# A change to a kernel

A Trainium2 kernel in raw Bass. Each change is traced through the code before it is run; then its result is given, and at the end why.

## The inputs

From the reference program:

~~~python
kernel_name = 'mk_decoder_postln_d1_seqx_r4_9c2466'
~~~

The reference program's inputs, by name, type and shape:

~~~text
x: float32 [4, 512, 512]
ctx_1024: float32 [4, 512, 256]
L0_attn_Wq: float32 [512, 512]
L0_attn_bq: float32 [512]
L0_attn_Wk: float32 [512, 512]
L0_attn_bk: float32 [512]
L0_attn_Wv: float32 [512, 512]
L0_attn_bv: float32 [512]
L0_attn_Wo: float32 [512, 512]
L0_attn_bo: float32 [512]
L0_xattn_Wq: float32 [128, 256]
L0_xattn_bq: float32 [128]
L0_xattn_Wk: float32 [128, 256]
L0_xattn_bk: float32 [128]
L0_ffn_w_gate: float32 [2048, 512]
L0_ffn_w_up: float32 [2048, 512]
L0_ffn_w_down: float32 [512, 2048]
~~~

## The kernel

This version passes the check below. Parts that the changes do not touch are left out, as marked.

~~~python
from contextlib import ExitStack
import numpy as np
import concourse.bass as bass
from concourse import mybir
F32 = mybir.dt.float32
F32R = mybir.dt.float32r
ALU = mybir.AluOpType
ACT = mybir.ActivationFunctionType
AX = mybir.AxisListType
P = 128
B, S, E = 4, 512, 512
H, D = 16, 32
CTX, DK = 256, 128
HID = 2048
ST = S // P
KT = E // P
CT = CTX // P
G = H // 4
TILES = 16
SLOTS = G * TILES
PROBS = 4
HT = HID // P
EPS = 1e-5
# ... lines 24 to 30 stand in the diff
NH = PAIRS * HT
NR = 2
ROTATE, ADD, SPLIT_QK = 1, 3, 5
AV, RECIPS, NORMALIZE, SPLIT_O = 20, 21, 25, 26
# ... lines 35 to 42 stand in the diff
         (("t", 3), 250, (4,), 2), (("a", 3), 252, (4,), 1)]
CHAINS = ("m0:0 c2:3 c3:4 m1:1 AV r15:0 t4:5 t5:6 m2:7 e4:3 e5:4 m3:0 e6:1 e7:2 c4:5 c5:6 t6:7 t7:3 a4:4 a5:0 o12:1 a6:2 a7:5 o13:6 "
          "e8:7 e9:3 o14:4 e10:0 e11:1 m4:2 o15:5 t8:6 t9:7 a8:3 a9:4 m5:0 u0:1 u1:2 c6:5 c7:6 a10:7 a11:3 t10:4 t11:0 m6:1 "
          "u2:2 u3:5 e12:6 e13:7 m7:3 e14:4 e15:0 m8:1 u4:2 u5:5 t12:6 t13:7 t14:3 t15:4 u6:0 a12:1 a13:2 m9:5 u7:6 u8:7 "
          "a14:3 a15:4 m10:0 u9:1 u10:2 u11:5 m11:6 u12:7 u13:2 m12:3 m13:4 m14:0 m15:1")
LENGTHS = {"c": 6, "e": 3, "t": 2, "a": 2, "u": 2, "r": 2, "m": 12, "o": 12}
FIRST_PAIR = ([("X2", n) for n in range(ST)] + [("T", 0), ("T", 1), ("B22", 0), ("T", 2), ("T", 3), ("B22", 1)] +
              [("T", n) for n in range(4, 2 * ST)])
HOPS = {"c": ((1, 2, 3), (1, 4, 8)), "t": ((1, 2), (1, 4)), "a": ((1, 2), (1, 4)), "u": ((1, 2), (1, 4)),
        "e": ((1, 2, 3), (1, 5, 10)), "m": ((1, 2, 3), (1, 9, 15)), "o": ((1, 2, 3, 5), (1, 1, 9, 15)), "r": ((1,), (1,))}
OPERANDS = {"A11": 0, "A12": 1, "A22": 2, "S1": 3, "S2": 4, "S3": 5, "S4": 6}
PRODUCTS = {"p1": ("A11", "B11"), "p2": ("A12", "B21"), "p3": ("S4", "B22"), "p4": ("A22", "T4"),
            "p5": ("S1", "T1"), "p6": ("S2", "T2"), "p7": ("S3", "T3")}
ORDER = ("p1", "p6", "p7", "p2", "p5", "p4", "p3")
SECOND_PAIR = [(name, half) for name in ("B11", "T2", "T3", "B21", "T1", "T4", "B22") for half in range(2)]
TURN = HT - 1
ROOTS = {h: (2 * ST + 2 * (h - 2), 2 * ST + 2 * (h - 2) + 1) for h in range(2, 2 + ST)}
NORMS = {h + 1: tiles for h, tiles in ROOTS.items()}
# ... lines 61 to 69 left out
def pj_bank(key, start):
    return {"q": 0, "k": 1, "r": 1, "b": 1}.get(key[0], start % TILES // 12)
def in_bank(n):
    return 0 < n
def units():
    out = []
    for n in range(GROUPS):
        out.append((("q", n), TILES * n - 29, (3, 3, 3, 3)))
        out.append((("k", n), TILES * n - 24, (4, 4, 4)))
        out.append((("r", n), TILES * n + RECIPS, (4,)))
    out.append((("b", 0), 15, (1, 1, 1, 1)))
    for b in range(B):
        for s in range(ST):
            if b or s < 2:
                out.append((("v", ST * b + s), TILES * G * b - 21 + (0, 4, 16, 20)[s], (3, 3, 3, 3)))
            out.append((("o", ST * b + s), TILES * G * b + (75, 79, 91, 95)[s], (3, 3, 3, 3)))
# ... lines 86 to 112 left out
def turned(n, u, k):
    late = (6 if k < SPLIT_QK else 4) if (n, u) == (1, 1) else 0
    return ENDS["qk"[u], n] + k + late
# ... lines 116 to 120 left out
def program(nc, ctx, d, out):
    def sb(name, shape, dt=F32, on=ctx):
        return on.enter_context(nc.sbuf_tensor(name, shape, dt))
    def sem(name):
        return ctx.enter_context(nc.semaphore(name))
    ident, mhalf, pbias = sb("ident", [P, P]), sb("mhalf", [P, 1]), sb("pbias", [P, 2])
    emax, nemax, esum, erec = (sb(n, [P, KT]) for n in ("emax", "nemax", "esum", "erec"))
    stats2, mv2, veps2, rstd2 = ([sb(f"{n}2", [P, 2 * ST, w])] for n, w in (("stats", 6), ("mv", 2), ("veps", 1), ("rstd", 1)))
    with ExitStack() as first:
        wv_hi, wv_lo = (sb(n, [P, KT, E], F32R, first) for n in ("wv_hi", "wv_lo"))
        x_raw = sb("x_raw", [P, 2, S], F32, first)
        w_hi, w_lo = (sb(n, [P, G, 2, KT, P], F32R, first) for n in ("w_hi", "w_lo"))
        xT_hi, xT_lo = (sb(n, [P, KT, S], F32R, first) for n in ("xT_hi", "xT_lo"))
        vg0 = sb("vg0", [P, ST, E], F32, first)
        cos, sin = sb("cos", [P, S], F32, first), sb("sin", [P, S], F32, first)
        raw, swp = sb("raw", [P, 2, S], F32, first), sb("swp", [P, S], F32, first)
        qk_hi = sb("qk_hi", [P, 2, S], F32R, first)
        ks0, qs0 = sb("ks0", [P, 4, S], F32R, first), sb("qs0", [P, 4, S], F32R, first)
        qs1, ks1 = sb("qs1", [P, 4, S], F32R, first), sb("ks1", [P, 4, S], F32R, first)
        prob, pT = sb("prob", [P, PROBS, S], F32, first), sb("pT", [P, 4, 10 * P], F32, first)
# ... lines 141 to 143 left out
        oT_hi, oT_lo = sb("oT_hi", [P, G, S], F32R, first), sb("oT_lo", [P, G, S], F32R, first)
        o, rb = sb("heads", [P, S], F32, first), sb("rb", [P, ST, 4, D], F32, first)
        mask, bo = sb("mask", [P, S], F32, first), sb("bo", [P, E], F32, first)
        nmax, rsum, rrec = sb("nmax", [P, 2, TILES], F32, first), sb("rsum", [P, 2, ST, 4], F32, first), sb("rrec", [P, TILES], F32, first)
        bcol = sb("bcol", [P, 3 * G], F32, first)
        stats, mv = sb("stats", [P, ST, 6], F32, first), sb("mv", [P, ST, 2], F32, first)
        rstd, veps, nmr = (sb(n, [P, ST], F32, first) for n in ("rstd", "veps", "nmr"))
    vg, qs, ks = [vg0, vg1], [qs0, qs1], [ks0, ks1]
    def cross_set(on, m):
        raw = sb(f"c_raw{m}", [P, CT, S], F32, on)
        with ExitStack() as early:
            hi, lo = sb(f"c_hi{m}", [P, CT, S], F32R, early), sb(f"c_lo{m}", [P, CT, S], F32R, early)
        e = sb(f"e{m}", [P, KT, S], F32, on)
        qk = [sb(f"{n}{m}", [P, 2, S], F32R, on) for n in ("cqk_hi", "cqk_lo")]
        x1T, att = ([sb(f"{n}_{part}{m}", [P, KT, S], F32R, on) for part in ("hi", "lo")] for n in ("x1T", "att"))
        return raw, (hi, lo), e, qk, x1T, att
# ... lines 160 to 165 left out
    t3_next, p1 = sb("t3_next", [P, ST, 2 * P]), sb("p1", [P, S])
    u2, u3, th, half, gated, gated_b = (sb(n, [P, S]) for n in ("u2", "u3", "th", "half", "gated", "gated_b"))
# ... lines 168 to 172 left out
    gates = [[sb(f"g_hi{n}", [P, 4, S], F32R), sb(f"g_lo{n}", [P, 4, S], F32R)] for n in range(2)]
    xb.append(sb("xb3", [P, ST, E]))
    x2T, x3T, t12T, t34T = ([sb(f"{n}_{m}", [P, k, S], F32R) for m in ("hi", "lo")]
# ... lines 176 to 181 left out
    wop_hi, wop_lo = [wop_hi0, wop_hi1], [wop_lo0, wop_lo1]
    wanted = {"B11": (x2T, 0), "B21": (x2T, 2), "B22": (x3T, 0), "T1": (t12T, 0), "T2": (t12T, 2), "T3": (t34T, 0), "T4": (t34T, 2)}
    fresh = {"B11": (xb[2], 0), "B21": (xb[2], 2), "B22": (xb[3], 2), "T1": (tsum[0], 0), "T2": (tsum[1], 0),
             "T3": (t3_next, 0), "T4": (tsum[1], 0)}
    flat = pT[:].rearrange("p h n -> p (h n)")
    stage = {0: flat[:, 0:2 * KT * P], 1: flat[:, 6 * KT * P:8 * KT * P], 2: flat[:, 8 * KT * P:10 * KT * P],
             3: res[:].rearrange("p s e -> p (s e)")[:, 0:2 * KT * P], "v": flat[:, 2 * KT * P:6 * KT * P],
             "o": vg1[:].rearrange("p s e -> p (s e)")}
    pj = ctx.enter_context(nc.psum_tensor("pj", [P, 2, S], F32))
    with ExitStack() as first:
        ps = first.enter_context(nc.psum_tensor("ps", [P, 2, S], F32))
        pa, pb, pc, pv = (first.enter_context(nc.psum_tensor(n, [P, S], F32)) for n in ("pa", "pb", "pc", "pv"))
    pg, pu = ctx.enter_context(nc.psum_tensor("pg", [P, S], F32)), ctx.enter_context(nc.psum_tensor("pu", [P, S], F32))
# ... lines 195 to 201 stand in the diff
    w0_in = [sem(f"w0_in{u}") for u in range(2)]
    w_in = {n: sem(f"w_in_{n}") for n in (1, 2, 3, "v", "o")}
    w_hi_done = {n: sem(f"w_hi_done_{n}") for n in (0, 1, 2, 3, "v", "o")}
    w_lo_done = {n: sem(f"w_lo_done_{n}") for n in (0, 1, 2, 3, "v", "o")}
    x0_in = [sem(f"x0_in{k}") for k in range(KT)]
    x_in = [sem(f"x_in{n}") for n in range(2)]
    xhi_done, xlo_done = sem("xhi_done"), sem("xlo_done")
    pj_full = [sem(f"pj_full{n}") for n in range(8)]
# ... lines 210 to 218 stand in the diff
    rec_done, rb_done, av_done, o_done = (sem(f"{n}_done") for n in ("rec", "rb", "av", "o"))
    r_done = sem("r_done")
    ohi_done, olo_done = sem("ohi_done"), sem("olo_done")
    res_in, res_done = sem("res_in"), sem("res_done")
    z_done, stats_done, mv_done, veps_done, rstd_done, x1_done = (
        sem(f"{n}_done") for n in ("z", "stats", "mv", "veps", "rstd", "x1"))
    x1_stored, nmr_done, spread_done, bo_done = (sem(n) for n in ("x1_stored", "nmr_done", "spread_done", "bo_done"))
    mhalf_done = sem("mhalf_done")
    p_in, p_hi_done, p_lo_done = sem("p_in"), sem("p_hi_done"), sem("p_lo_done")
    c_in, x1_in = [sem(f"c_in{n}") for n in range(2)], [sem(f"x1_in{b}") for b in range(B)]
    chi_done, clo_done = sem("chi_done"), sem("clo_done")
    cqk_moved, cqkhi_done, cqklo_done = (sem(f"cqk{n}") for n in ("_moved", "hi_done", "lo_done"))
    emax_done, nemax_done, e_done, erec_done, att_done = (
        sem(n) for n in ("emax_done", "nemax_done", "e_done", "erec_done", "att_done"))
# ... lines 233 to 250 left out
    def pair_bank(h, name):
        return six[(len(ORDER) * h + ORDER.index(name)) % 6]
    def pair_gated(h, b):
        return [g[:, 2 * (h % 2) + b, :] for g in gates[h // 2 % 2]]
    def pair_down(h):
        return [w[:, h % 2, :] for w in downs[h // 2 % 2]]
    def made(h, name):
        return len(ORDER) * h + ORDER.index(name) + 1
    def twice(h, b):
        return 2 * h + b + 1
    def buffers_free(eng, h):
        if h >= 4:
            eng.wait_ge(part_full, 2 * ST * (h // 2 - 1))
# ... lines 264 to 269 stand in the diff
    def first_pair(n):
        what, s = FIRST_PAIR[n]
        if what == "X2":
            return [v[:, :, s * P:(s + 1) * P] for v in x2T], KT
        if what == "B22":
            return [v[:, :, 2 * s * P:2 * (s + 1) * P] for v in x3T], 2
        return [v[:, :, s // 2 * P:(s // 2 + 1) * P] for v in (t12T, t34T)[s % 2]], KT
    def second_pair(n):
        name, side = SECOND_PAIR[n]
        held, k = wanted[name]
        return [v[:, k:k + 2, 2 * side * P:2 * (side + 1) * P] for v in held]
    def emptied(eng, key):
        kind, n = key
        if kind in "qk" and in_bank(n):
            eng.wait_ge(sin_done, 2 * n + "qk".index(kind) + 1)
            return
        done = {"q": raw_done[0], "k": raw_done[1], "v": v_done, "b": bo_done, "r": r_done, "o": z_done,
                "c": cqk_moved, "e": e_done, "t": t1lo_done, "a": alo_done, "m": z2_done[0], "u": t2lo_done}[kind]
        eng.wait_ge(done, n + 1)
    def o_slot(n):
        return TILES * n + (SPLIT_O if n % G or n < G else SPLIT_O + 10)
    block = ctx.enter_context(nc.Block())
    @block.sync
    def _(sp):
        def load_w(n):
            src = {"v": d["w_v"], "o": d["wo"]}[n] if n in ("v", "o") else d["w_qk"][n * P:(n + 1) * P, :]
            sp.dma_start(stage[n], src).then_inc(w_in[n], 16)
        def load_x(n):
# ... lines 298 to 328 stand in the diff
                sp.wait_ge(xlo_done, B * KT)
                sp.dma_start(p_raw[:], d["w_ctx"]).then_inc(p_in, 16)
# ... lines 331 to 337 stand in the diff
        def features(b):
            sp.wait_ge(x1_stored, 16 * (b + 1))
            if b == 0:
                full(sp, ("k", GROUPS - 1))
            elif b == 1:
# ... lines 343 to 349 stand in the diff
        def weights(h):
            if h == 0:
                full(sp, ("c", 2 * B - 1))
            elif h == 1:
                full(sp, ("a", 3 * KT - 1))
                sp.wait_ge(cqklo_done, 2 * (B - 1))
            else:
                sp.wait_ge(woplo_done, 4 * (h - 1))
                sp.wait_ge(dnlo_done, h - 1)
            j = h % HT
            sp.dma_start(f_raw[h % NR][:], d["w_ffn"][j * P:(j + 1) * P, :]).then_inc(raw_in[h % NR], 16)
# ... lines 361 to 378 stand in the diff
                sp.dma_start(prob[:, k, :], d["xT"][k * P:(k + 1) * P, :]).then_inc(x0_in[k], 16)
        load_w("v")
# ... lines 381 to 403 stand in the diff
                load_x(KT * (b + 1) + LOAD_X.index(at))
            if t >= 0 and b < B and at == 45:
                if b:
                    sp.wait_ge(x1_stored, 16 * b)
                else:
                    sp.wait_ge(w_lo_done[3], 1)
                sp.dma_start(res[:], d["x"][b * P:(b + 1) * P, :]).then_inc(res_in, 16)
            for n in range(B):
                if t == LOAD_X1[n]:
                    features(n)
                if t == LOAD_CONTEXT[n]:
                    context(n)
            for h in range(4):
# ... lines 417 to 441 left out
    def _(pe):
        def products(key):
            kind, n = key
            if kind in "qk":
                u = "qk".index(kind)
                return [(w[:, n % G, u, k, :], x[:, k, :]) for k in range(KT)
# ... lines 448 to 470 left out
            if kind in "ta":
                of = xb[n // ST] if kind == "t" else e_of[n // ST % 2]
                return [(of[:, n % ST, k * P:(k + 1) * P], ident[:]) for k in range(KT)]
            if kind == "u":
                what, s = FIRST_PAIR[n]
                if what == "X2":
                    return [(xb[0][:, s, k * P:(k + 1) * P], ident[:]) for k in range(KT)]
                if what == "B22":
                    return [(xb[1][:, r, k * P:(k + 1) * P], ident[:]) for k in (2, 3) for r in (2 * s, 2 * s + 1)]
                sums = tsum[s // 2 % 2][:].rearrange("p o m -> p (o m)")
                return [(sums[:, (4 * (s % 2) + k) * P:(4 * (s % 2) + k + 1) * P], ident[:]) for k in range(4)]
            return [(rb[:, s, :, :].rearrange("p r d -> p (r d)"), ident[:]) for s in range(ST)]
        def inputs(key, i):
            kind, n = key
            if kind in "qkv":
                of = n // G if kind in "qk" else n // ST
                if i % 3 == 0:
                    pe.wait_ge(xhi_done, KT * of + i // 3 + 1)
                if i % 3 == 2:
                    pe.wait_ge(xlo_done, KT * of + i // 3 + 1)
            if kind in "qk" and i < 2 and n < G:
                pe.wait_ge((w_hi_done, w_lo_done)[i][n], 1 if n else "qk".index(kind) + 1)
            if kind == "v" and i % 3 < 2 and n == 0:
                pe.wait_ge((w_hi_done, w_lo_done)[i % 3]["v"], i // 3 + 1)
            if kind == "o" and i % 3 == 0:
                pe.wait_ge(w_hi_done["o"], i // 3 + 1)
                pe.wait_ge(w_lo_done["o"], i // 3 + 1)
                pe.wait_ge(ohi_done, G * (n // ST) + i // 3 + 1)
# ... lines 499 to 505 stand in the diff
                    pe.wait_ge(w_in["o"], 16)
                if kind == "c":
                    pe.wait_ge(p_lo_done, 1)
                    pe.wait_ge(clo_done, n // 2 + 1)
                if kind == "e":
                    pe.wait_ge(cqkhi_done, 2 * (n // KT) + 2)
                    pe.wait_ge(cqklo_done, 2 * (n // KT) + 2)
                if kind == "t":
                    pe.wait_ge(x1_in[n // ST], 16)
                if kind == "a":
                    pe.wait_ge(att_done, n + 1)
                if kind == "m":
# ... lines 518 to 527 left out
        def unit(key, first, count):
            at, index = PLACE[key]
            pairs = products(key)
            for i in range(first, first + count):
                if i == 0 and index:
                    emptied(pe, BANKS[at][index - 1])
                if i == 0 and at == 2:
                    pe.wait_ge(o_done, min((STARTS[key] - AV) // TILES + 1, GROUPS))
                if i == 0 and at in (3, 4) and index == 0:
                    pe.wait_ge(max_done, SCORES)
                if i == 0 and at in (5, 6, 7) and index == 0:
                    pe.wait_ge((a_moved, b_moved, c_moved)[at - 5], GROUPS * ST)
                inputs(key, i)
                if key[0] in "rtau":
                    mm = pe.transpose(over[at][:, i * P:(i + 1) * P], *pairs[i])
                else:
                    mm = pe.matmul(over[at], *pairs[i], start=i == 0, stop=i == len(pairs) - 1)
            if first + count == len(pairs):
                mm.then_inc(pj_full[at], 1)
# ... lines 547 to 557 stand in the diff
            pe.matmul(ps[:, t % 2, 0:w], qs[n % 2][:, r, s * P:(s + 1) * P], ks[n % 2][:, r, 0:w],
                      start=True, stop=True).then_inc(s_done, 1)
# ... lines 560 to 566 stand in the diff
            for k in range(s + 1):
                dst = (pb, pc, pb, pa)[s]
                c = (k if s else 3) * P
                mm = pe.transpose(dst[:, c:c + P], prob[:, t % PROBS, k * P:(k + 1) * P], ident[:])
            mm.then_inc(t_done, 1)
        def weighted(n):
            for moved in (a_moved, b_moved, c_moved):
                pe.wait_ge(moved, 4 * n + 4)
            pe.wait_ge(v_done, ST * (n // G) + ST)
            if n:
                pe.wait_ge(o_done, n)
            for key in BANKS[2]:
                if 0 < TILES * n + AV - STARTS[key] < TILES:
                    emptied(pe, key)
            for k, s, count, at in WEIGHTED:
                for r in range(4):
                    c = n % G * P + D * r
                    mm = pe.matmul(pv[D * r:D * r + D, s * P:(s + count) * P], vg[n // G % 2][:, k, c:c + D],
                                   pT[:, r, at * P:(at + count) * P], start=(k == 0), stop=(k == s + count - 1),
                                   tile_position=(0, D * r))
            mm.then_inc(av_done, 1)
        def three(dst, n, stationary, moving, first=True, final=True):
            for part, (a, c) in enumerate(((0, 0), (1, 0), (0, 1))):
                for k in range(n):
                    mm = pe.matmul(dst, stationary(k)[a], moving(k)[c], start=(first and part == 0 and k == 0),
                                   stop=(final and part == 2 and k == n - 1))
            return mm
        for t in range(BEGIN, END):
# ... lines 595 to 601 left out
            for n in range(GROUPS):
                if t == (TILES * n + AV if n < GROUPS - 1 else LAST_AV):
# ... lines 604 to 653 left out
        def renewed(n):
# ... lines 655 to 665 left out
            for j in range(4):
                mm = pe.transpose(pd[:, 2 + n % 2, j * P:(j + 1) * P], blocks[j], ident[:])
            mm.then_inc(t2_full, 1)
        def part(c, b, s, dst, first=True, final=True):
            cols = slice(s * P, (s + 1) * P)
            return three(dst, 2, lambda j: [g[:, cols] for g in pair_gated(2 * c + j, b)],
# ... lines 672 to 722 left out
    def _(act):
# ... lines 724 to 729 left out
        def split_x(n):
            k = n % KT
            if n < KT:
                act.wait_ge(x0_in[k], 16)
                act.copy(xT_hi[:, k, :], prob[:, k, :]).then_inc(xhi_done, 1)
            else:
                if k == 0:
                    full(act, ("k", n - 1))
                act.wait_ge(x_in[n % 2], 16 * ((n - KT) // 2 + 1))
                act.copy(xT_hi[:, k, :], x_raw[:, n % 2, :]).then_inc(xhi_done, 1)
        def project(key):
            kind, n = key
            src = over[PLACE[key][0]]
            full(act, key)
            if kind == "v":
# ... lines 745 to 754 stand in the diff
                act.activation(raw[:, u, :], src, ACT.Identity, bias=bcol[:, c:c + 1]).then_inc(raw_done[u], 1)
        def split_qk(n, u):
            act.wait_ge(rot_done, 2 * n + u + 1)
            act.copy(qk_hi[:, u, :], raw[:, u, :]).then_inc(qkhi_done, 1)
        def exp(t):
            n, i, s = t // TILES, t % TILES, ROW[t % ST]
            w = (s + 1) * P
            act.wait_ge(max_done, t + 1)
            act.activation(prob[:, t % PROBS, 0:w], prob[:, t % PROBS, 0:w], ACT.Exp, bias=nmax[:, n % 2, i:i + 1], scale=-1.0,
                           accum_out=rsum[:, n % 2, s, i // ST:i // ST + 1]).then_inc(exp_done, 1)
        def move_a(h):
            if h >= 4:
                act.wait_ge(av_done, h // 4)
# ... lines 768 to 770 left out
        def move_r(n):
            full(act, ("r", n))
# ... lines 773 to 779 left out
        def context_half(b):
# ... lines 781 to 783 left out
            if b >= 2:
                full(act, ("a", KT * (b - 1) - 1))
            act.wait_ge(c_in[b % 2], 16 * (b // 2 + 1))
            act.copy(c_parts[b % 2][0][:].rearrange("p k s -> p (k s)"), c_raw[b % 2][:].rearrange("p k s -> p (k s)")).then_inc(chi_done, 1)
        def context_move(n):
            full(act, ("c", n))
# ... lines 790 to 799 left out
        def t_half(kind, n):
            full(act, (kind, n))
            hi, done = {"t": (x1T[n // ST % 2][0], t1hi_done), "a": (att[n // KT % 2][0], ahi_done)}[kind]
            act.copy(hi[:, :, n % ST * P:(n % ST + 1) * P], over[PLACE[kind, n][0]].rearrange("p (k m) -> p k m", m=P)).then_inc(done, 1)
        def pair_input(n):
            full(act, ("u", n))
# ... lines 806 to 820 left out
        def basic_operands(h):
# ... lines 822 to 825 left out
            if h == 0:
                full(act, ("a", 3 * KT - 1))
            if h == 1:
                full(act, ("m", 3 * ST - 1))
# ... lines 830 to 834 left out
        def pair_rows(h):
            if h < 2:
                full(act, ("a", B * KT - 1))
# ... lines 838 to 897 left out
        for t in range(BEGIN, END):
# ... lines 899 to 902 left out
            for n in range(GROUPS):
                if t == hop(("r", n), 0):
                    move_r(n)
            for key, start, counts, _ in UNITS:
                if key[0] in "qkv" and t == ENDS[key]:
                    project(key)
            for n in range(GROUPS):
                for u in range(2):
                    if t == turned(n, u, SPLIT_QK):
# ... lines 912 to 921 left out
            b, at = t // (TILES * G), t % (TILES * G)
            if t >= 0 and b < B - 1 and at in SPLIT_X:
                split_x(KT * (b + 1) + SPLIT_X.index(at))
# ... lines 925 to 953 left out
    def _(dve):
        def split_w(n):
            dve.wait_ge(w_hi_done[n], 1)
            hi, lo = (w[:, n, :, :, :].rearrange("p a k m -> p (a k m)") for w in (w_hi, w_lo))
            dve.tensor_tensor(lo, stage[n], hi.bitcast(F32), ALU.subtract).then_inc(w_lo_done[n], 1)
# ... lines 959 to 962 left out
        def first_add(u):
            dve.wait_ge(cos_done, u + 1)
            dve.wait_ge(sin_done, u + 1)
            dve.tensor_tensor(raw[:, u, :], raw[:, u, :], swapped(0, u), ALU.add).then_inc(rot_done, 1)
# ... lines 967 to 969 left out
        def swapped(n, u):
            return over[PLACE["qk"[u], n][0]] if n else (pa, pb)[u][:]
        def swap(n, u):
            dve.wait_ge(raw_done[u], n + 1)
            dve.stream_shuffle(swapped(n, u), raw[:, u, :], SWAP).then_inc(swap_done, 1)
        def times_sin(n, u):
            if n:
                dve.wait_ge(rot_done, 2 * n + u)
            dve.wait_ge(swap_done, 2 * n + u + 1)
            dve.tensor_tensor(swp[:] if n else swapped(0, u), swapped(n, u), sin[:], ALU.mult).then_inc(sin_done, 1)
        def row_max(t):
            n, i, s = t // TILES, t % TILES, ROW[t % ST]
            w = (s + 1) * P
            dve.wait_ge(s_done, t + 1)
# ... lines 984 to 990 stand in the diff
        def move_b(h):
            if h >= 4:
                dve.wait_ge(av_done, h // 4)
            dve.wait_ge(t_done, ST * h + 3)
            dve.tensor_copy(pT[:, h % 4, 0:8 * P].rearrange("p (k u m) -> p u k m", u=2, m=P)[:, 0, :, :],
                            pb[:].rearrange("p (k m) -> p k m", m=P)).then_inc(b_moved, 1)
        def move_c(h):
            dve.wait_ge(t_done, ST * h + 4)
            dve.tensor_copy(pT[:, h % 4, 8 * P:10 * P], pc[:, 0:2 * P]).then_inc(c_moved, 1)
        def spread_bias():
            dve.wait_ge(const_in, 48)
            dve.tensor_copy(rb[:].rearrange("p g r d -> p g (r d)"),
# ... lines 1003 to 1009 stand in the diff
            dve.reciprocal(rrec[:], rsum[:, n % 2, :, :].rearrange("p s r -> p (s r)")).then_inc(rec_done, 1)
            dve.wait_ge(rec_done, n + 1)
            dve.tensor_copy(rb[:], rrec[:].rearrange("p (s r) -> p s r", r=4).unsqueeze(3)
                            .to_broadcast([P, ST, 4, D])).then_inc(rb_done, 1)
        def normalize(n):
            dve.wait_ge(av_done, n + 1)
            dve.wait_ge(r_done, n + 1)
            dve.tensor_tensor(o[:], pv[:], o[:], ALU.mult).then_inc(o_done, 1)
        def summed(n):
            if n % ST == 0:
                dve.wait_ge(res_done, n + ST)
            full(dve, ("o", n))
# ... lines 1022 to 1028 left out
        def energy_max(n):
            i = n % KT
            full(dve, ("e", n))
# ... lines 1032 to 1042 left out
        def t_half(kind, n):
            (hi, lo), hi_done, done = {"t": (x1T[n // ST % 2], t1hi_done, t1lo_done), "a": (att[n // KT % 2], ahi_done, alo_done)}[kind]
            cols = slice(n % ST * P, (n % ST + 1) * P)
            dve.wait_ge(hi_done, n + 1)
            dve.tensor_tensor(lo[:, :, cols], over[PLACE[kind, n][0]].rearrange("p (k m) -> p k m", m=P),
                              hi[:, :, cols].bitcast(F32), ALU.subtract).then_inc(done, 1)
        def pair_input(n):
            (hi, lo), k = first_pair(n)
# ... lines 1051 to 1053 left out
            dve.tensor_tensor(lo, over[PLACE["u", n][0]].rearrange("p (k m) -> p k m", k=k), hi.bitcast(F32),
                              ALU.subtract).then_inc(t2lo_done, 1)
        def renewed(n):
            hi, lo = second_pair(n)
            dve.wait_ge(t2hi_done, len(FIRST_PAIR) + n + 1)
            dve.tensor_tensor(lo, pd[:, 2 + n % 2, :].rearrange("p (k m) -> p k m", k=2), hi.bitcast(F32),
                              ALU.subtract).then_inc(t2lo_done, 1)
        def mixed(n):
            tile = xb[n // ST][:, n % ST, :]
            full(dve, ("m", n))
# ... lines 1064 to 1082 left out
        def pair_rows(h):
            dve.wait_ge(dnhi_done, h + 1)
            hi, lo = pair_down(h)
            dve.tensor_tensor(lo, f_raw[h % NR][:, 2 * KT * P:], hi.bitcast(F32), ALU.subtract).then_inc(dnlo_done, 1)
# ... lines 1087 to 1099 left out
        def pair_rest(h):
            dve.wait_ge(ghi_done, twice(h, 1))
            hi, lo = pair_gated(h, 1)
            dve.tensor_tensor(lo, gated_b[:], hi.bitcast(F32), ALU.subtract).then_inc(glo_b_done, 1)
        def pair_step(h):
# ... lines 1105 to 1138 left out
            dve.scalar_tensor_tensor(half[:], th[:], 1.0, pair_bank(h, "p2"), ALU.add, ALU.mult).then_inc(gate_read, 1)
# ... lines 1140 to 1155 left out
            dve.scalar_tensor_tensor(gated[:], half[:], 0.5, pair_bank(h, "p4"), ALU.mult, ALU.mult).then_inc(gated_done, 1)
# ... lines 1157 to 1172 left out
            dve.scalar_tensor_tensor(half[:], th[:], 1.0, pair_bank(h, "p3"), ALU.add, ALU.mult).then_inc(gate_read, 1)
# ... lines 1174 to 1177 left out
            dve.scalar_tensor_tensor(gated_b[:], half[:], 0.5, pair_bank(h, "p5"), ALU.mult, ALU.mult).then_inc(gated_done, 1)
# ... lines 1179 to 1193 left out
        for t in range(BEGIN, END):
# ... lines 1195 to 1200 left out
            if t >= AV and (t - AV) % TILES == 0 and (t - AV) // TILES < GROUPS:
                recips((t - AV) // TILES)
            for n in range(GROUPS):
                for u in range(2):
                    if n and t == turned(n, u, ROTATE):
                        swap(n, u)
                    if n and t == turned(n, u, ROTATE + 1):
# ... lines 1208 to 1215 left out
            for n in range(GROUPS):
                if t == (TILES * n + NORMALIZE if n < GROUPS - 1 else hop(("r", n), 0) + 3):
# ... lines 1218 to 1255 left out
    def _(pool):
        def times_cos(n, u):
            pool.wait_ge(swap_done, 2 * n + u + 1)
            pool.tensor_tensor(raw[:, u, :], raw[:, u, :], cos[:], ALU.mult).then_inc(cos_done, 1)
        def add(n, u):
            pool.wait_ge(cos_done, 2 * n + u + 1)
            pool.wait_ge(sin_done, 2 * n + u + 1)
            pool.tensor_tensor(raw[:, u, :], raw[:, u, :], swp[:], ALU.add).then_inc(rot_done, 1)
        def split_qk(n, u):
            pool.wait_ge(qkhi_done, 2 * n + u + 1)
            pool.tensor_tensor(raw[:, u, :].bitcast(F32R), raw[:, u, :], qk_hi[:, u, :].bitcast(F32),
                               ALU.subtract).then_inc(qklo_done, 1)
        def split_o(n):
            g = n % G
            pool.wait_ge(o_done, n + 1)
            if n >= G and g == 0:
                full(pool, ("o", ST * (n // G) - 1))
# ... lines 1273 to 1279 left out
        def split_w(n, k):
# ... lines 1281 to 1284 left out
            else:
                hi, lo = (w[:, n, :, :, :].rearrange("p a k m -> p (a k m)") for w in (w_hi, w_lo))
                pool.tensor_tensor(lo, stage[n], hi.bitcast(F32), ALU.subtract).then_inc(w_lo_done[n], 1)
        def residual(b):
# ... lines 1289 to 1291 left out
            for s in range(ST):
                pool.tensor_tensor(res[:, s, :], res[:, s, :], bo[:], ALU.add).then_inc(res_done, 1)
# ... lines 1294 to 1301 left out
        def context_rest(b):
# ... lines 1303 to 1306 left out
            if b == 1:
                pool.wait_ge(s_done, TILES * (GROUPS - 1))
            pool.wait_ge(chi_done, b + 1)
            hi, lo = c_parts[b % 2]
            pool.tensor_tensor(lo[:].rearrange("p k s -> p (k s)"), c_raw[b % 2][:].rearrange("p k s -> p (k s)"),
                               hi[:].rearrange("p k s -> p (k s)").bitcast(F32), ALU.subtract).then_inc(clo_done, 1)
        def context_query(n):
            hi, lo = cqk[n // 2 % 2]
            pool.wait_ge(cqkhi_done, n + 1)
            pool.tensor_tensor(lo[:, n % 2, :], c_raw[n // 2 % 2][:, n % 2, :], hi[:, n % 2, :].bitcast(F32),
# ... lines 1317 to 1339 left out
        def sums(s):
# ... lines 1341 to 1344 left out
            if s >= 2:
                full(pool, ("u", FIRST_PAIR.index(("T", 2 * (s - 2) + 1))))
# ... lines 1347 to 1352 left out
        def next_sums(k):
# ... lines 1354 to 1357 left out
            for s in range(ST):
# ... lines 1359 to 1362 left out
                dst, a, c = ((tsum[0][:, s, :], low3, low2), (t3_next[:, s, :], high3, low3),
                             (tsum[1][:, s, :], high3, tsum[0][:, s, :]), (tsum[1][:, s, :], tsum[1][:, s, :], high2))[k]
                pool.tensor_tensor(dst, a, c, ALU.subtract).then_inc(tnext_done, 1)
        def weight_sums(h):
# ... lines 1367 to 1372 left out
            else:
                full(pool, ("e", B * KT - 1))
# ... lines 1375 to 1380 left out
        def operands(h):
            raw_w = f_raw[h % NR]
            hi, lo = wop_hi[h % 2][:].bitcast(F32), wop_lo[h % 2]
            pool.wait_ge(wophi_done, 3 * h + 1)
            if h >= 2:
                pool.wait_ge(product_done, made(h - 2, "p3"))
            pool.tensor_tensor(lo[:, 0:2, :], raw_w[:, 0:4 * P].rearrange("p (o m) -> p o m", o=2), hi[:, 0:2, :],
                               ALU.subtract).then_inc(woplo_done, 1)
            pool.wait_ge(wophi_done, 3 * h + 2)
            pool.tensor_tensor(lo[:, 2, :], raw_w[:, 6 * P:8 * P], hi[:, 2, :], ALU.subtract).then_inc(woplo_done, 1)
            pool.wait_ge(wophi_done, 3 * h + 3)
            for k in (0, 2):
                pool.tensor_tensor(lo[:, 3 + k:5 + k, :], wsum[:, k:k + 2, :], hi[:, 3 + k:5 + k, :],
                                   ALU.subtract).then_inc(woplo_done, 1)
        def pair_rest(h, b):
            pool.wait_ge(ghi_done, twice(h, b))
# ... lines 1397 to 1402 stand in the diff
            for n in range(B * ST):
                if t == hop(("o", n), 2):
                    root1(n)
            for n in range(GROUPS):
                for u in range(2):
                    if t == turned(n, u, ROTATE):
                        times_cos(n, u)
                    if n and t == turned(n, u, ADD):
                        add(n, u)
                    if t == turned(n, u, SPLIT_QK) + (n == 0):
                        split_qk(n, u)
                if t == (o_slot(n) if n < GROUPS - 1 else hop(("r", n), 0) + 7):
                    split_o(n)
            b, at = t // (TILES * G), t % (TILES * G)
            if t >= 0 and b < B - 1 and at in SPLIT_X:
                split_x(KT * (b + 1) + SPLIT_X.index(at))
# ... lines 1419 to 1453 left out
                    root(n)
            if TURN - 3 <= h < TURN:
                next_sums(h - TURN + 3)
            if h in (HT + 2, HT + 3):
                for s in range(ST):
                    last_root(ST * (h - HT - 2) + s)
        pair_rest(NH - 1, 1)
        for n in range(2 * ST):
            last_root(2 * ST + n)
def layouts(a):
    def tiles(w):
        return w.reshape(-1, P, w.shape[1]).transpose(1, 0, 2)
    pos = np.arange(S, dtype=np.float32)
# ... lines 1467 to 1485 stand in the diff
        "cT": a["ctx_1024"].reshape(B, S, CT, P).transpose(0, 3, 2, 1).reshape(B * P, CT * S),
        "w_ctx": np.stack([tiles(a[f"L0_xattn_W{n}"].T) for n in "qk"]).transpose(1, 0, 2, 3).reshape(P, 2 * CT * DK),
        "bctx": np.stack([a["L0_xattn_bq"], a["L0_xattn_bk"]]).T,
        "w_ffn": np.concatenate(
            [w.reshape(HT, P, KT, P).transpose(0, 3, 2, 1).reshape(HT, P, KT * P)
             for w in (a["L0_ffn_w_gate"], a["L0_ffn_w_up"])] +
            [a["L0_ffn_w_down"].T.reshape(HT, P, E)], axis=2).reshape(HT * P, 2 * KT * P + E),
    }
def kernel(**inputs):
    import concourse.bacc as bacc
    from concourse.bass_utils import run_bass_kernel_spmd
    nc = bacc.Bacc("TRN2", target_bir_lowering=False, num_devices=1)
    arrays, d = {}, {}
    for name, a in layouts({k: np.asarray(v) for k, v in inputs.items()}).items():
        a = np.ascontiguousarray(a)
        arrays[f"in_{name}"] = a
        d[name] = nc.dram_tensor(f"in_{name}", a.shape, F32, kind="ExternalInput").ap()
    out = nc.dram_tensor("out", (B * P, ST * E), F32, kind="ExternalOutput").ap()
    decoder_layer(nc, d, out)
    got = run_bass_kernel_spmd(nc, [arrays], core_ids=[0]).results[0]["out"]
    return got.reshape(B, P, ST, E).transpose(0, 2, 1, 3).reshape(B, S, E)
~~~

## The check

Each version is built for the chip and then run in the instruction-level simulator with its race detector on. The run must end, and the outputs must be finite and agree with the reference within bounds. A version can fail by a data race, a semaphore race, a deadlock, NaN or inf, wrong values, a read of memory that it has not written, or a refusal by the build. The simulator fills memory that was never written with NaN and refuses most reads of bytes that still belong to an earlier tile.

## Change 1, to the kernel above

~~~diff
--- before.py
+++ after.py
@@ -24,7 +24,7 @@
 MASKED = -1e30
 LAG = 3
 ROW = (3, 2, 0, 1)
-SWAP = [i ^ 1 for i in range(32)]
+SWAP = [i ^ 4 for i in range(32)]
 GROUPS = B * G
 SCORES = GROUPS * TILES
 PAIRS = B // 2
@@ -35,8 +35,8 @@
 BEGIN = -29
 SPLIT_W = {(1, 0): (-22, -20), (2, 0): (-11, -11), (3, 0): (17, 17)}
 SPLIT_LATE = {("o", 0): 18, ("o", 1): 20, ("o", 2): 22, ("o", 3): 24}
-LOAD_X = (10, 11, 30, 32)
-SPLIT_X = (29, 31, 34, 36)
+LOAD_X = (10, 11, 30, 31)
+SPLIT_X = (29, 30, 33, 35)
 CROSS = [(("c", 0), 224, (6,), 0), (("c", 1), 228, (6,), 0), (("t", 0), 232, (4,), 1), (("e", 0), 234, (3,), 0),
          (("t", 1), 235, (4,), 2), (("e", 1), 236, (3,), 1), (("e", 2), 239, (3,), 0), (("t", 2), 239, (4,), 2),
          (("e", 3), 241, (3,), 1), (("a", 0), 243, (4,), 0), (("a", 1), 247, (4,), 0), (("a", 2), 248, (4,), 1),
@@ -195,7 +195,7 @@
     pd = ctx.enter_context(nc.psum_tensor("pd", [P, ST, E], F32))
     over = [pj[:, 0, :], pj[:, 1, :], pv[:], ps[:, 0, :], ps[:, 1, :], pa[:], pb[:], pc[:]]
     six = [pg[:], pu[:], pj[:, 0, :], pj[:, 1, :], pd[:, 0, :], pd[:, 1, :]]
-    scratch = nc.dram_tensor("qk_scratch", (GROUPS * 4 * P, S), F32, kind="Internal").ap()
+    scratch = nc.dram_tensor("qk_scratch", (4 * P, S), F32, kind="Internal").ap()
     x1_dram = nc.dram_tensor("x1_scratch", (B * P, ST * E), F32, kind="Internal").ap()
     WEIGHTED = [(0, 0, 1, 6), (0, 1, 1, 8), (1, 1, 1, 9), (0, 2, 2, 0), (1, 2, 2, 2), (2, 2, 2, 4), (3, 3, 1, 7)]
     const_in, late_in = sem("const_in"), sem("late_in")
@@ -210,9 +210,10 @@
     raw_done = [sem(f"raw_done{u}") for u in range(2)]
     swap_done, sin_done, cos_done, rot_done = (sem(f"{n}_done") for n in ("swap", "sin", "cos", "rot"))
     qkhi_done, qklo_done = sem("qkhi_done"), sem("qklo_done")
+    q_stacked, k_stacked = ([sem(f"{u}_stacked{n}") for n in range(2)] for u in "qk")
     stored = [sem(f"stored{u}") for u in range(2)]
-    stacked = [sem(f"stacked{u}") for u in range(2)]
-    first_q, first_k = [sem(f"first_q{r}") for r in range(2)], [sem(f"first_k{r}") for r in range(4)]
+    bo_in, mask_done = sem("bo_in"), sem("mask_done")
+    first_q, first_k = [sem(f"first_q{r}") for r in range(2)], [sem(f"first_k{r}") for r in range(3)]
     v_done = sem("v_done")
     s_done, max_done, exp_done, t_done = (sem(f"{n}_done") for n in ("s", "max", "exp", "t"))
     a_moved, b_moved, c_moved = (sem(f"{n}_moved") for n in "abc")
@@ -264,6 +265,12 @@
     def tail_bank(n):
         return (pair_bank(NH - 1, "p2"), pair_bank(NH - 1, "p4"), pair_bank(NH - 1, "p3"), pair_bank(NH - 1, "p5"),
                 pd[:, 2, :], pd[:, 3, :], pair_bank(NH - 1, "p6"), pair_bank(NH - 1, "p7"))[n]
+    def sources_free(eng, u, n):
+        if n == 1:
+            eng.wait_ge((first_q, first_k)[u][0], 64)
+            eng.wait_ge(stored[u], 32)
+        else:
+            eng.wait_ge((q_stacked, k_stacked)[u][(n - 1) % 2], 64 * (n // 2))
     def full(eng, key):
         at, index = PLACE[key]
         eng.wait_ge(pj_full[at], index + 1)
@@ -298,31 +305,33 @@
             if n >= KT + 2:
                 sp.wait_ge(xlo_done, n - 1)
             sp.dma_start(x_raw[:, n % 2, :], d["xT"][n * P:(n + 1) * P, :]).then_inc(x_in[n % 2], 16)
-        def store(n, u, lo):
-            rows = (4 * n + 2 * lo + u) * P
-            if n == 0:
-                sp.wait_ge((qkhi_done, qklo_done)[lo], u + 1)
+        def half(u, lo):
+            return raw[:, u, :] if lo else qk_hi[:, u, :].bitcast(F32)
+        def store(u, lo):
+            sp.wait_ge((qkhi_done, qklo_done)[lo], u + 1)
+            for j in range(4):
+                if lo == (j // 2 if u == 0 else j % 2):
+                    head = raw[0:P:4, u, :] if lo else qk_hi[0:P:4, u, :].bitcast(F32)
+                    sp.dma_start((qs0, ks0)[u][D * j:D * j + D, 0, :].bitcast(F32), head).then_inc((first_q, first_k)[u][0], 16)
+            sp.dma_start(scratch[(2 * lo + u) * P:(2 * lo + u + 1) * P, :], half(u, lo)).then_inc(stored[u], 16)
+        def first_stack():
+            for u in range(2):
+                sp.wait_ge(stored[u], 32)
+                for r, count in ((1, 3),) if u == 0 else ((1, 1), (2, 2)):
+                    for j in range(4):
+                        rows = (2 * (j // 2 if u == 0 else j % 2) + u) * P
+                        heads = scratch[rows:rows + P, :].rearrange("(d r) s -> d r s", r=4)
+                        sp.dma_start((qs0, ks0)[u][D * j:D * j + D, r:r + count, :].bitcast(F32),
+                                     heads[:, r:r + count, :]).then_inc((first_q, first_k)[u][r], 16)
+        def stack(n, u):
+            if n >= 2 and u == 0:
+                sp.wait_ge(s_done, TILES * (n - 1))
+            for lo in range(2):
+                sp.wait_ge((qkhi_done, qklo_done)[lo], 2 * n + u + 1)
                 for j in range(4):
                     if lo == (j // 2 if u == 0 else j % 2):
-                        head = raw[0:D, u, :] if lo else qk_hi[0:D, u, :].bitcast(F32)
-                        sp.dma_start((qs0, ks0)[u][D * j:D * j + D, 0, :].bitcast(F32), head).then_inc((first_q, first_k)[u][0], 16)
-            if lo:
-                sp.wait_ge(qklo_done, 2 * n + u + 1)
-                sp.dma_start(scratch[rows:rows + P, :], raw[:, u, :]).then_inc(stored[u], 16)
-            else:
-                sp.wait_ge(qkhi_done, 2 * n + u + 1)
-                sp.dma_start(scratch[rows:rows + P, :], qk_hi[:, u, :].bitcast(F32)).then_inc(stored[u], 16)
-        def stack(n):
-            if n >= 2:
-                sp.wait_ge(s_done, TILES * (n - 1))
-            for u in range(2):
-                sp.wait_ge(stored[u], 32 * (n + 1))
-                for j in range(4):
-                    lo = j // 2 if u == 0 else j % 2
-                    rows = (4 * n + 2 * lo + u) * P
-                    dst = (qs, ks)[u]
-                    sp.dma_start(dst[n % 2][D * j:D * j + D, :, :].bitcast(F32),
-                                 scratch[rows:rows + P, :].rearrange("(r d) s -> d r s", d=D)).then_inc(stacked[n % 2], 16)
+                        sp.dma_start((qs, ks)[u][n % 2][D * j:D * j + D, :, :].bitcast(F32),
+                                     half(u, lo)).then_inc((q_stacked, k_stacked)[u][n % 2], 16)
         def context(b):
             if b == 0:
                 full(sp, ("v", B * ST - 1))
@@ -331,7 +340,7 @@
                 sp.dma_start(pbias[:], d["bctx"]).then_inc(p_in, 16)
             elif b == 1:
                 for u in range(2):
-                    sp.wait_ge(stored[u], 32 * GROUPS)
+                    sources_free(sp, u, GROUPS)
             else:
                 sp.wait_ge(cqklo_done, 2 * (b - 1))
             sp.dma_start(c_raw[b % 2][:], d["cT"][b * P:(b + 1) * P, :]).then_inc(c_in[b % 2], 16)
@@ -343,7 +352,7 @@
                 sp.wait_ge(av_done, GROUPS - G)
             elif b == 2:
                 for u in range(2):
-                    sp.wait_ge(stored[u], 32 * GROUPS)
+                    sources_free(sp, u, GROUPS)
             else:
                 sp.wait_ge(av_done, GROUPS)
             sp.dma_start(xb[b][:], x1_dram[b * P:(b + 1) * P, :]).then_inc(x1_in[b], 16)
@@ -361,18 +370,6 @@
         def finished_rows(b):
             sp.wait_ge(tile_done, ST * (b + 1))
             sp.dma_start(out[b * P:(b + 1) * P, :], xb[b][:]).then_inc(out_done, 16)
-        def first_stack():
-            for u in range(2):
-                sp.wait_ge(stored[u], 32)
-                for r in range(1, 2 if u == 0 else 4):
-                    for j in range(4):
-                        rows = (2 * (j // 2 if u == 0 else j % 2) + u) * P
-                        if u == 0:
-                            sp.dma_start(qs0[D * j:D * j + D, 1:4, :].bitcast(F32),
-                                         scratch[rows + D:rows + P, :].rearrange("(r d) s -> d r s", d=D)).then_inc(first_q[1], 16)
-                        else:
-                            sp.dma_start(ks0[D * j:D * j + D, r, :].bitcast(F32),
-                                         scratch[rows + D * r:rows + D * r + D, :]).then_inc(first_k[r], 16)
         for u in range(2):
             sp.dma_start(stage[0][:, u * KT * P:(u + 1) * KT * P], d["w_qk"][0:P, u * KT * P:(u + 1) * KT * P]).then_inc(w0_in[u], 16)
             for k in (2 * u, 2 * u + 1):
@@ -381,23 +378,23 @@
         for dst, name in ((bcol, "bcol"), (cos, "cos"), (sin, "sin")):
             sp.dma_start(dst[:], d[name]).then_inc(const_in, 16)
         load_w(1)
-        for dst, name in ((ident, "ident"), (mask, "mask"), (bo, "bo")):
-            sp.dma_start(dst[:], d[name]).then_inc(late_in, 16)
+        sp.dma_start(ident[:], d["ident"]).then_inc(late_in, 16)
+        sp.dma_start(mask[:, S - P:S], d["mask"]).then_inc(late_in, 16)
         load_w(2)
         for t in range(BEGIN, END):
             for n in range(GROUPS):
                 for u in range(2):
-                    if t == turned(n, u, SPLIT_QK):
-                        store(n, u, 0)
-                    if t == turned(n, u, SPLIT_QK + 1):
-                        store(n, u, 1)
-                if t == TILES * n - (11 if n == 1 else 13):
-                    if n:
-                        stack(n)
-                    else:
-                        first_stack()
-            if t == 5:
+                    if n == 0 and t == turned(n, u, SPLIT_QK):
+                        store(u, 0)
+                    if n == 0 and t == turned(n, u, SPLIT_QK + 1):
+                        store(u, 1)
+                    if t == (turned(n, u, SPLIT_QK + 1) if n == 1 else TILES * n - 16) and n:
+                        stack(n, u)
+                if n == 0 and t == -13:
+                    first_stack()
+            if t == 6:
                 load_w("o")
+                sp.dma_start(bo[:], d["bo"]).then_inc(bo_in, 16)
                 load_w(3)
             b, at = t // (TILES * G), t % (TILES * G)
             if t >= 0 and b < B - 1 and at in LOAD_X:
@@ -499,7 +496,7 @@
                 pe.wait_ge(olo_done, G * (n // ST) + i // 3 + 1)
             if kind == "r":
                 pe.wait_ge(rb_done, n + 1)
-                pe.wait_ge(late_in, 48)
+                pe.wait_ge(late_in, 32)
             if i == 0:
                 if kind == "b":
                     pe.wait_ge(spread_done, 1)
@@ -547,11 +544,13 @@
         def scores(t):
             n, r, s = t // TILES, t % TILES // ST, ROW[t % ST]
             if t % TILES == 0 and n:
-                pe.wait_ge(stacked[n % 2], 128 * ((n + 1) // 2))
+                pe.wait_ge(q_stacked[n % 2], 64 * ((n + 1) // 2))
+                pe.wait_ge(k_stacked[n % 2], 64 * ((n + 1) // 2))
             if n == 0 and t % ST == 0:
                 if r < 2:
                     pe.wait_ge(first_q[r], 64)
-                pe.wait_ge(first_k[r], 64)
+                if r < 3:
+                    pe.wait_ge(first_k[r], 64)
             if t >= 2:
                 pe.wait_ge(max_done, t - 1)
             w = max(2, s + 1) * P
@@ -560,7 +559,7 @@
         def transposes(t):
             h, s = t // ST, ROW[t % ST]
             if t == 0:
-                pe.wait_ge(late_in, 48)
+                pe.wait_ge(late_in, 32)
             pe.wait_ge(exp_done, t + 1)
             if h and s:
                 pe.wait_ge((c_moved, b_moved, a_moved)[s - 1], h)
@@ -745,10 +744,8 @@
                 act.copy(vg[n // ST % 2][:, n % ST, :], src).then_inc(v_done, 1)
             else:
                 u = "qk".index(kind)
-                if n == 1:
-                    act.wait_ge((first_q, first_k)[u][0], 64)
                 if n:
-                    act.wait_ge(stored[u], 32 * n)
+                    sources_free(act, u, n)
                 else:
                     act.wait_ge(const_in, 48)
                 c = 3 * (n % G) + u
@@ -984,7 +981,8 @@
             if t >= PROBS:
                 dve.wait_ge(t_done, t + 1 - PROBS)
             elif t == 0:
-                dve.wait_ge(late_in, 48)
+                dve.wait_ge(late_in, 32)
+                dve.wait_ge(mask_done, 1)
                 dve.wait_ge(xlo_done, KT)
             dve.tensor_tensor_reduce(prob[:, t % PROBS, 0:w], ps[:, t % 2, 0:w], mask[:, S - w:S], -D ** -0.5, 3e38,
                                      ALU.add, ALU.min, accum_out=nmax[:, n % 2, i:i + 1]).then_inc(max_done, 1)
@@ -1003,7 +1001,7 @@
                             bcol[:].rearrange("p (g n) -> p g n", n=3)[:, :, 2:3].to_broadcast([P, G, P])).then_inc(spread_done, 1)
         def add_bias():
             full(dve, ("b", 0))
-            dve.wait_ge(late_in, 48)
+            dve.wait_ge(bo_in, 16)
             dve.tensor_tensor(bo[:], over[PLACE["b", 0][0]], bo[:], ALU.add).then_inc(bo_done, 1)
         def recips(n):
             dve.wait_ge(exp_done, TILES * (n + 1))
@@ -1397,6 +1395,7 @@
             hi, lo = pair_gated(h, b)
             pool.tensor_tensor(lo, (gated, gated_b)[b][:], hi.bitcast(F32), ALU.subtract).then_inc((glo_done, glo_b_done)[b], 1)
         pool.memset(mhalf[:], -0.5).then_inc(mhalf_done, 1)
+        pool.memset(mask[:, 0:S - P], 0.0).then_inc(mask_done, 1)
         pool.wait_ge(mhalf_done, 1)
         pool.wait_ge(const_in, 48)
         for t in range(BEGIN, END):
@@ -1467,19 +1466,20 @@
     theta = np.power(np.float32(10000.0), -np.arange(0, D, 2, dtype=np.float32) / D)
     def halves(w):
         return w.reshape(P, KT, G, P)
-    angle = pos[None, :] * np.tile(np.repeat(theta, 2), 4)[:, None]
-    sign = np.tile(np.array([-1.0, 1.0], np.float32), P // 2)[:, None]
-    mask = np.zeros((P, S), np.float32)
-    mask[:, S - P:] = np.triu(np.full((P, P), MASKED, np.float32), 1)
+    def by_dim(w):
+        return w.reshape(*w.shape[:-1], 4, D).swapaxes(-1, -2).reshape(w.shape)
+    angle = pos[None, :] * np.repeat(theta, 8)[:, None]
+    sign = np.tile(np.repeat(np.array([-1.0, 1.0], np.float32), 4), D // 2)[:, None]
+    mask = np.triu(np.full((P, P), MASKED, np.float32), 1)
     x = a["x"]
-    qk = np.stack([halves(tiles(a[f"L0_attn_W{n}"])) for n in "qk"])
+    qk = np.stack([by_dim(halves(tiles(a[f"L0_attn_W{n}"]))) for n in "qk"])
     return {
         "xT": x.reshape(B, S, KT, P).transpose(0, 2, 3, 1).reshape(B * KT * P, S),
         "x": x.reshape(B, ST, P, E).transpose(0, 2, 1, 3).reshape(B * P, ST * E),
         "w_qk": qk.transpose(3, 1, 0, 2, 4).reshape(G * P, 2 * KT * P),
         "w_v": tiles(a["L0_attn_Wv"]).reshape(P, KT * E),
         "wo": tiles(a["L0_attn_Wo"]).reshape(P, KT * E),
-        "bcol": np.stack([a[f"L0_attn_b{n}"].reshape(G, P) for n in "qkv"]).transpose(2, 1, 0).reshape(P, 3 * G),
+        "bcol": np.stack([by_dim(a[f"L0_attn_b{n}"].reshape(G, P)) if n in "qk" else a[f"L0_attn_b{n}"].reshape(G, P) for n in "qkv"]).transpose(2, 1, 0).reshape(P, 3 * G),
         "bo": np.broadcast_to(a["L0_attn_bo"], (P, E)),
         "cos": np.cos(angle), "sin": np.sin(angle) * sign,
         "mask": mask, "ident": np.eye(P, dtype=np.float32),
~~~

### Trace

1. The hunks in order.
- `SWAP` becomes `i ^ 4`, the partner of the rotary shuffle.
- `LOAD_X` and `SPLIT_X` move some slots by one.
- `scratch` shrinks to (4*P, S).
- Semaphores: `stacked` goes; `q_stacked`, `k_stacked`, `bo_in` and `mask_done` arrive; `first_k` has 3 entries.
- `sources_free` is new.
- SP: `half` is new; `store(u, lo)`, `first_stack` and `stack(n, u)` are rewritten. Two waits in `context` and `features` use `sources_free`.
- SP loads: `ident` and the last P columns of `mask` on `late_in`; `bo` at t == 6 on `bo_in`.
- PE, ACT and DVE: waits change (32 for 48, new semaphores).
- Pool: memset of `mask[:, 0:S - P]`.
- Host: `by_dim` on q/k weights and biases, new `angle`, `sign` and `mask`.

2. Host layout. `by_dim` reshapes the last axis to (4, D) and swaps, so column 32r+d moves to 4d+r. Weights and q/k biases both get it; the v bias does not, and v weights are unchanged. `np.repeat(theta, 8)` gives partition p theta[p//8], and (4d+r)//8 = d//2, as the head layout needs. `sign` is -1 for d even and +1 for d odd. Rotary partners d and d^1 sit at p and p^4; 4 is below 32, so the shuffle stays within 32 partitions. Consistent.

3. Does `stack` put rows where scores expect them? Scores read `qs[n % 2][:, r, ...]` with partition 32j+d. The destination is `[D*j:D*j+D, :, :]`, shape [32,4,512]; the source `half(u, lo)` is [128,512]. Flat order maps source row 4d+r to (d, r). Both hold 65536 elements. Differing shapes with equal counts already occur in `sp.dma_start(res[:], d["x"][...])`, [128,4,512] from [128,2048]. Each side takes partitions only from dim 0, which is what the Trainium skill's DMA page demands; later dims stay in the row. The part choice `lo == (j // 2 if u == 0 else j % 2)` gives q hi,hi,lo,lo and k hi,lo,hi,lo, the four cross products. That SBUF sides have 32 and 128 partitions is the least proven form here.

4. Group 0. `head = raw[0:P:4, u, :]` takes partitions 0,4,...,124, head 0 for d = 0..31. The step of 4 rows is in dim 0. The one-row-step rule on the SBUF page is stated for compute engines; for a DMA the skill forbids only later dims that step partitions. `first_stack` views scratch as "(d r) s -> d r s" with r=4, so row 4d+r again. q loads r=1..3 on `first_q[1]`, 4 DMAs = 64. k loads r=1 on `first_k[1]` and r=2,3 on `first_k[2]`, 64 each. Scores with r=3 wait nothing new, but r=2 on the same PE queue already waited `first_k[2]` ≥ 64, which covers both heads. Index 3 is never used, given `if r < 3`.

5. Scratch reads and size. Rows (2*lo+u)*P run 0..3 blocks, inside 4*P. `first_stack` waits `stored[u]` ≥ 32, both halves. Only group 0 uses scratch, so there is no reuse.

6. Can ACT overwrite `raw` while a DMA reads it? For n=1, `sources_free` waits `first_q[0]`/`first_k[0]` ≥ 64 (four head DMAs) and `stored[u]` ≥ 32 (two). For n=2 it waits index 1 ≥ 64, stack(1). For n=3, index 0 ≥ 64, stack(2). For n=4, index 1 ≥ 128, stacks 1 and 3. For GROUPS=16, index 1 ≥ 512: stacks 1,3,...,15 are eight, 64 each. `qk_hi` is rewritten by ACT later than its own `project`, so it is covered too. Pool and DVE touch `raw` behind `raw_done` and `swap_done` of the new project.

7. Is a count ever met by the wrong DMAs? stack(3,0) shares `q_stacked[1]` with stack(1,0). It waits `s_done` ≥ 32, and scores of group 1 waited `q_stacked[1]` and `k_stacked[1]` ≥ 64. So the first 64 have fully landed. The same holds for stack(4) with `s_done` ≥ 48 against stack(2). stack(2) against group 0 uses different semaphores from `first_q`.

8. Buffer reuse in `qs`/`ks`. stack(n) writes n%2, last read by group n-2, whose matmuls end at s_done = 16(n-1); that is the wait. For u=1 there is no wait of its own, but SP issues u=0 first in the same slot and already passed it. n=1 writes `qs1`, `ks1` for the first time. PE waits 64*((n+1)//2): n=1 64, n=2 64, n=3 128, n=15 512. All agree with the increments.

9. Does SP's order deadlock? The definition of `ENDS` is left out; from unit starts q ends near 16n-26 and k near 16n-21. stack(n) for n≥2 stands at 16n-16, waiting for scores below 16(n-1) and the k split near slot 16n-16. ACT needs stack(n-1) at about 16n-26, issued at 16n-32. For n=1, stack(1,0) is near -4 and stack(1,1) near 5, after `first_stack` at -13, and ACT's q project of group 2 comes near 6 to 7. Even if SP runs behind, the producers it awaits need only earlier SP instructions. The final wait for 512 needs stack(15) at 224; the old wait needed a store near 225, so the new issue is no later. `LOAD_CONTEXT` values are left out.

10. x tiles. The load at 30 (n=6) waits `xlo_done` ≥ 5, made by the split at 29; the load at 31 waits ≥ 6, from the split at 30. Splits at 33 and 35 then use them. stack(3) at 32 comes after both loads. The q units of group 4 start at 35 and wait on `xhi_done` per tile. Overwriting `xT` at 29 is guarded by `full(act, ("k", n - 1))`, k of group 3, ending near 27; PE runs matmuls in order, so earlier q and v units are done.

11. Mask. Pool zeroes columns 0..383 and the DMA fills 384..511 from a [128,128] triangle. `row_max(0)` waits `late_in` ≥ 32 and `mask_done` ≥ 1, and later DVE reads follow on that queue. The two writes touch disjoint bytes. `late_in` totals exactly 32. `bo` is read by `add_bias` behind `bo_in` ≥ 16; its first line in `residual` is left out. Is any 48 left on `late_in`? None among printed lines; `const_in` still gets three loads, so its 48 stands.

12. Names. `half` inside the sync function shadows the SBUF tensor only there, and printed SP code never uses that tensor. Semaphores grow by three (13 for 10). `raw` halves and destinations are all F32 after bitcast, so no DMA cast arises on SP.

13. Weighing. No ordering gap, count mismatch or layout error was found. The riskiest new access is the direct SBUF to SBUF stack reading `raw[:, u, :]` before ACT rewrites it; `eng.wait_ge((q_stacked, k_stacked)[u][(n - 1) % 2], 64 * (n // 2))` closes it. What remains is the reshaping DMA form and hidden waits. The forecast is a pass.

Verdict before the run: it passes the check (chance of passing: 84 in 100).

### Result

The version passed the check. It also gave the right result on a Trainium2 chip.

## Why change 1 passed

A near version read memory that it had not written, or went out of bounds:

~~~text
RuntimeError: Attempt to read data for sbuf tensor qs0 (id: 31) accessed memory that's uninitialized
~~~

From that version to this one (the hunks that bear on the fault; one other is left out):

~~~diff
--- before.py
+++ after.py
@@ -196,4 +196,5 @@
     over = [pj[:, 0, :], pj[:, 1, :], pv[:], ps[:, 0, :], ps[:, 1, :], pa[:], pb[:], pc[:]]
     six = [pg[:], pu[:], pj[:, 0, :], pj[:, 1, :], pd[:, 0, :], pd[:, 1, :]]
+    scratch = nc.dram_tensor("qk_scratch", (4 * P, S), F32, kind="Internal").ap()
     x1_dram = nc.dram_tensor("x1_scratch", (B * P, ST * E), F32, kind="Internal").ap()
     WEIGHTED = [(0, 0, 1, 6), (0, 1, 1, 8), (1, 1, 1, 9), (0, 2, 2, 0), (1, 2, 2, 2), (2, 2, 2, 4), (3, 3, 1, 7)]
@@ -211,4 +212,5 @@
     qkhi_done, qklo_done = sem("qkhi_done"), sem("qklo_done")
     q_stacked, k_stacked = ([sem(f"{u}_stacked{n}") for n in range(2)] for u in "qk")
+    stored = [sem(f"stored{u}") for u in range(2)]
     bo_in, mask_done = sem("bo_in"), sem("mask_done")
     first_q, first_k = [sem(f"first_q{r}") for r in range(2)], [sem(f"first_k{r}") for r in range(3)]
@@ -266,6 +268,6 @@
     def sources_free(eng, u, n):
         if n == 1:
-            for loaded in (first_q, first_k)[u]:
-                eng.wait_ge(loaded, 64)
+            eng.wait_ge((first_q, first_k)[u][0], 64)
+            eng.wait_ge(stored[u], 32)
         else:
             eng.wait_ge((q_stacked, k_stacked)[u][(n - 1) % 2], 64 * (n // 2))
@@ -306,16 +308,20 @@
         def half(u, lo):
             return raw[:, u, :] if lo else qk_hi[:, u, :].bitcast(F32)
-        def first_head(u, lo):
+        def store(u, lo):
             sp.wait_ge((qkhi_done, qklo_done)[lo], u + 1)
             for j in range(4):
                 if lo == (j // 2 if u == 0 else j % 2):
-                    sp.dma_start((qs0, ks0)[u][D * j:D * j + D, 0, :].bitcast(F32),
-                                 raw[0:P:4, u, :] if lo else qk_hi[0:P:4, u, :].bitcast(F32)).then_inc((first_q, first_k)[u][0], 16)
+                    head = raw[0:P:4, u, :] if lo else qk_hi[0:P:4, u, :].bitcast(F32)
+                    sp.dma_start((qs0, ks0)[u][D * j:D * j + D, 0, :].bitcast(F32), head).then_inc((first_q, first_k)[u][0], 16)
+            sp.dma_start(scratch[(2 * lo + u) * P:(2 * lo + u + 1) * P, :], half(u, lo)).then_inc(stored[u], 16)
         def first_stack():
-            for j in range(4):
-                sp.dma_start(qs0[D * j:D * j + D, 1, :].bitcast(F32), qk_hi[1:P:4, 0, :].bitcast(F32)).then_inc(first_q[1], 16)
-            for r, count in ((1, 1), (2, 2)):
-                for j in range(4):
-                    sp.dma_start(ks0[D * j:D * j + D, r, :].bitcast(F32), qk_hi[r:P:4, 1, :].bitcast(F32)).then_inc(first_k[r], 16)
+            for u in range(2):
+                sp.wait_ge(stored[u], 32)
+                for r, count in ((1, 3),) if u == 0 else ((1, 1), (2, 2)):
+                    for j in range(4):
+                        rows = (2 * (j // 2 if u == 0 else j % 2) + u) * P
+                        heads = scratch[rows:rows + P, :].rearrange("(d r) s -> d r s", r=4)
+                        sp.dma_start((qs0, ks0)[u][D * j:D * j + D, r:r + count, :].bitcast(F32),
+                                     heads[:, r:r + count, :]).then_inc((first_q, first_k)[u][r], 16)
         def stack(n, u):
             if n >= 2 and u == 0:
~~~

Group 0 is the easiest place to break. `scores` reads `qs[n % 2][:, r, s * P:(s + 1) * P]` for r = 0 to 3, and nothing but the group 0 loads fills `qs0` before that. `store` fills only row 0. `for r, count in ((1, 3),) if u == 0 else ((1, 1), (2, 2))` together with `r:r + count` fills q rows 1 to 3 and k rows 1, then 2 and 3. `rearrange("(d r) s -> d r s", r=4)` picks source row 4d+r.

The near version's `first_stack` wrote `qs0[D * j:D * j + D, 1, :]` and no other q row. Rows 2 and 3 of `qs0` stayed unwritten, and the message names `qs0`. The reader is likely the first matmul with r = 2, since the message names no instruction. Its `ks0` loop also ignored `count`, so `ks0` row 3 was unwritten, and it took every part from `qk_hi`, leaving out the low parts. What those two would have done is not run.

The detour through `scratch` adds a DRAM write before a read, closed by `sp.wait_ge(stored[u], 32)`: two stores of 16 each. The rule that each element is written before it is read comes from the message and the check. That a DMA has landed only at its full count comes from the Trainium skill's DMA page.

The trace in hindsight. The forecast was right. Step 4 decided it: it listed q rows 1 to 3 and k rows 1, 2 and 3, and step 5 closed the scratch order. The counts 64, 128 and 512, the waits 32 and 48, and 13 semaphores for 10 all recount correctly. The result settles step 3's doubt about copying a [128,512] source into a [32,4,512] destination, and step 4's about `raw[0:P:4, u, :]`, both in the simulator and in the reported chip run. Step 9 estimated slots because `ENDS` is left out, and step 11 left the first line of `residual` open; both rested on unseen lines. Step 13 ranked the rewrite of `raw` above row coverage of `qs0`, where the near version failed.

To carry over. When a special first-trip load is split into row 0 and a remainder, list every row each DMA writes, for each operand, and compare with every row index the matmuls read; a loop variable such as `count` must appear in the slice.
